# A change to a kernel

A Trainium2 kernel in raw Bass. Each change is traced through the code before it is run; then its result is given, and at the end why.

## The inputs

The reference program's inputs, by name, type and shape:

~~~text
x: float32 [1, 128, 256]
ctx_768: float32 [1, 12544, 192]
L0_xattn_Wq: float32 [256, 256]
L0_xattn_bq: float32 [256]
L0_xattn_Wk: float32 [192, 256]
L0_xattn_bk: float32 [256]
L0_xattn_Wv: float32 [192, 256]
L0_xattn_bv: float32 [256]
L0_xattn_W1: float32 [256, 512]
L0_xattn_b1: float32 [512]
L0_xattn_W2: float32 [512, 256]
L0_xattn_b2: float32 [256]
L0_attn_c_attn_w: float32 [256, 768]
L0_attn_c_attn_b: float32 [768]
L0_attn_c_proj_w: float32 [256, 256]
L0_attn_c_proj_b: float32 [256]
L0_ffn_Wg: float32 [256, 8]
L0_ffn_bg: float32 [8]
L0_ffn_W1: float32 [8, 256, 1024]
L0_ffn_b1: float32 [8, 1024]
L0_ffn_W2: float32 [8, 1024, 256]
L0_ffn_b2: float32 [8, 256]
L1_xattn_Wq: float32 [256, 1024]
L1_xattn_Wk: float32 [192, 1024]
L1_xattn_Wv: float32 [192, 1024]
L1_xattn_Wo: float32 [1024, 256]
L1_xattn_bo: float32 [256]
L1_attn_W: float32 [256, 256]
L1_ffn_router_kernel_DE: float32 [256, 8]
L1_ffn_kernel_gating_EDF: float32 [8, 256, 512]
L1_ffn_kernel_up_EDF: float32 [8, 256, 512]
L1_ffn_kernel_down_EFD: float32 [8, 512, 256]
~~~

## The kernel

This version passes the check below. Parts that the changes do not touch are left out, as marked.

~~~python
from contextlib import ExitStack
import concourse.bass as bass
from concourse import mybir
F32 = mybir.dt.float32
F16 = mybir.dt.float16
ALU = mybir.AluOpType
ACT = mybir.ActivationFunctionType
AX = mybir.AxisListType
P = 128
EPS = 1e-5
EXP_SHIFT = 8 * 0.6931471805599453
class Queue:
    def __init__(self, sem):
        self.sem, self.count, self.steps, self.known = sem, 0, [], {}
    def do(self, build):
        self.steps.append([build, None])
        return self
    def mark(self):
        assert self.steps[-1][1] is None
        self.count += 1
        self.steps[-1][1] = self.sem
        return (self.sem, self.count)
    def wait(self, *tokens):
        for sem, value in tokens:
            if self.known.get(sem.name, 0) < value:
                self.known[sem.name] = value
                self.steps.append([lambda e, s=sem, v=value: e.wait_ge(s, v), "wait"])
        return self
    def settle(self):
        token = self.mark()
        self.wait(token)
        return token
    def run(self, engine):
        for build, sem in self.steps:
            ins = build(engine)
            if sem is not None and sem != "wait":
                ins.then_inc(sem, 1)
class Landing:
    def __init__(self, sem):
        self.sem, self.total = sem, 0
    def load(self, queue, out, in_):
        self.total += 16
        queue.steps.append([lambda e, o=out, i=in_, s=self.sem: e.dma_start(o, i).then_inc(s, 16), "wait"])
        return (self.sem, self.total)
def perceiver_kernel(nc, d, out):
    _, N_TOK, D = d["x"].shape
    _, M, C = d["ctx_768"].shape
    H = 16
    NE = d["L0_ffn_Wg"].shape[1]
# ... lines 50 to 52 left out
    NT = M // P
    CH = 7
    NCH = NT // CH
    assert NT % CH == 0
    CW = CH * C
    VS = 32.0
    MAXC = 448
    MAXB = 2
    NMAX = M // (MAXC * MAXB)
    assert NMAX * MAXC * MAXB == M
    DIRECT = (2, 5, 8, 11)
    CB_ROW = C - P
    R_ROW, C_ROW, K_C = 64, 66, 68
    ctx = ExitStack()
    with ctx:
        def sb(name, shape, dt):
            return ctx.enter_context(nc.sbuf_tensor(name, shape, dt))
        def sem(name):
            return ctx.enter_context(nc.semaphore(name))
# ... lines 72 to 74 left out
        ctxT_c = sb("ctxT_c", [P, M], F16)
        q_all = sb("q_all", [P, 5, H * P], F16)
        q_a_hi, q_a_lo, q_b, q_c, q_m = (q_all[:, n, :] for n in range(5))
        scratch = q_all[:, :, :].rearrange("p a b -> p (a b)").bitcast(F32)
        p16 = sb("p16", [P, 4, 8 * P], F16)
        stage = sb("stage", [P, 2 * CW + 2 * CW], F32)
        ctx32 = stage[:, 0:2 * CW].rearrange("p (s n) -> p s n", s=2)
        ctx16 = stage[:, 2 * CW:4 * CW].bitcast(F16).rearrange("p (s t c) -> p s t c", s=2, t=CH)
        tail = stage[:, 4096:4 * CW]
        bias2 = tail[0:8, 0:D]
        wg = tail[:, 256:272].rearrange("p (a n) -> p a n", a=2)
        bias_rows = tail[0:8, 784:784 + D]
        wv16 = sb("wv16", [P, 4, 1024], F16)
        v16 = sb("v16", [P, 2, 8 * 130], F16)
        W = sb("W", [P, 9744], F32)
        x = sb("x_tok", [P, D], F32)
        xn = sb("xn", [P, D], F32)
        xnT = sb("xnT", [P, 2, P], F32)
        att = sb("att", [P, 1024], F32)
        ident = sb("ident", [P, P], F32)
        ident16 = sb("ident16", [P, P], F16)
# ... lines 96 to 102 left out
        ps = ctx.enter_context(nc.psum_tensor("ps", [P, 8, 512], F32))
        def row_select(n):
            return ident[0:8, n:n + 1].to_broadcast([8, P])
        pe, act, dve, pool, sp = (Queue(sem(f"{n}_done")) for n in ("pe", "act", "dve", "pool", "sp"))
        ld_x = Landing(sem("ld_x"))
        ld_bias = Landing(sem("ld_bias"))
        ld_w = Landing(sem("ld_w"))
        ld_w2 = Landing(sem("ld_w2"))
        ld_exp = [Landing(sem(f"ld_exp{n}")) for n in range(3)]
        ld_ctx = [Landing(sem(f"ld_ctx{n}")) for n in range(2)]
        ld_rows = Landing(sem("ld_rows"))
        st_out = Landing(sem("st_out"))
        def mm(out, lhsT, rhs, start, stop, **kw):
            pe.do(lambda e: e.matmul(out, lhsT, rhs, start=start, stop=stop, **kw))
        def tp(out, in_, idt):
            pe.do(lambda e: e.transpose(out, in_, idt))
        def copy(q, out, in_):
            if q is act:
                q.do(lambda e: e.copy(out, in_))
            else:
                q.do(lambda e: e.tensor_copy(out, in_))
        def tt(q, out, a, b, op):
            q.do(lambda e: e.tensor_tensor(out, a, b, op))
        def ts(q, out, a, s1, s2, op0, op1=None):
            if op1 is None:
                q.do(lambda e: e.tensor_scalar(out, a, s1, None, op0))
            else:
                q.do(lambda e: e.tensor_scalar(out, a, s1, s2, op0, op1))
        def reduce(out, in_, axis, op):
            return dve.do(lambda e: e.tensor_reduce(out, in_, axis, op))
        def reciprocal(out, in_):
            return dve.do(lambda e: e.reciprocal(out, in_))
        def exp(out, in_, scale=1.0):
            act.do(lambda e: e.activation(out, in_, ACT.Exp, scale=scale))
        def scaled(out, in_):
            act.do(lambda e: e.mul(out, in_, VS))
        def clear(out, value):
            dve.do(lambda e: e.memset(out, value))
        def gelu(out, in_, bias):
            act.do(lambda e: e.activation(out, in_, ACT.Gelu_apprx_tanh, bias=bias))
        def weigh(y, w):
            dve.do(lambda e: e.scalar_tensor_tensor(out=x[:, :], in0=y, scalar=w, in1=x[:, :],
                                                    op0=ALU.mult, op1=ALU.add))
        def bc(ap, axis, shape):
            return ap.unsqueeze(axis).to_broadcast(shape)
        def layernorm(ready, bank=0):
            stats, mv, rstd = small[:, 0:6], small[:, 6:8], small[:, 8:9]
            dve.wait(*ready)
            dve.do(lambda e: e.bn_stats(stats, x[:, :])).settle()
            dve.do(lambda e: e.bn_aggr(mv, stats)).settle()
            ts(dve, rstd, mv[:, 1:2], EPS, None, ALU.add)
            var_ready = dve.mark()
            pool.wait(var_ready)
            tt(pool, rstd, rstd, minus_half[:, :], ALU.pow)
            rstd_ready = pool.mark()
            dve.wait(rstd_ready)
            ts(dve, xn[:, :], x[:, :], mv[:, 0:1], rstd, ALU.subtract, ALU.mult)
            normed = dve.mark()
            pe.wait(normed)
            for i in range(2):
                tp(ps[:, bank, i * P:(i + 1) * P], xn[:, i * P:(i + 1) * P], ident[:, :])
            turned = pe.mark()
            act.wait(turned)
            copy(act, xnT[:, :, :], ps[:, bank, 0:2 * P].rearrange("p (a b) -> p a b", a=2))
            return act.mark()
        def residual(y, ready):
            dve.wait(ready)
            tt(dve, x[:, :], y, x[:, :], ALU.add)
            return dve.settle()
        def transpose_act(src, n, dst, ready, bank, idt=None):
            pe.wait(*ready)
            for i in range(n):
                tp(ps[:, bank + i // 4, (i % 4) * P:(i % 4 + 1) * P], src[:, i * P:(i + 1) * P], ident[:, :])
            turned = pe.mark()
            act.wait(turned)
            nb = -(-n // 4)
            w = min(n, 4) * P
            copy(act, dst.rearrange("p (b i) q -> p b (i q)", b=nb), ps[:, bank:bank + nb, 0:w])
            return act.mark()
# ... lines 182 to 196 left out
        for t, n, w in ((head16, 8, 16), (head64, 2, 64)):
            pool.do(lambda e, t=t, n=n, w=w: e.affine_select(
                out=t[:, :], in_=t[:, :], compare_op=ALU.is_ge, fill=0.0, base=w - 1,
                pattern=[[w, n]], channel_multiplier=-1))
        pool.do(lambda e: e.affine_select(out=lower[:, :, :], in_=lower[:, :, :], compare_op=ALU.is_ge,
                                          fill=0.0, base=-1, pattern=[[1, NE], [-1, NE]],
                                          channel_multiplier=0))
        constants = pool.mark()
        dve.do(lambda e: e.memset(ctxT_c[CB_ROW:P, :], 1.0))
        dve.do(lambda e: e.memset(q_c[CB_ROW:P, :], 0.0))
        dve.do(lambda e: e.memset(q_m[CB_ROW:P, :], 0.0))
        col_in = att[:, 0:P]
        dve.do(lambda e: e.memset(col_in, 0.0))
        blank = dve.mark()
        dve.wait(constants)
        copy(dve, ident16[:, :], ident[:, :])
        ident16_ready = dve.mark()
        x_in = ld_x.load(sp, x[:, :], d["x"][0])
        sp.wait(blank)
        CL, row = {}, 0
        for name, n in (("L0_xattn_bq", 2), ("L0_xattn_bk", 2), ("L0_xattn_bv", 2), ("L0_xattn_b1", 4),
                        ("L0_attn_c_attn_b", 4)):
            CL[name] = row
# ... lines 220 to 226 left out
        def col(name, i):
            return cols[:, CL[name] + i:CL[name] + i + 1]
        pe.wait(constants, biases_in)
        tp(ps[:, 7, 0:P], col_in, ident[:, :])
        turned = pe.mark()
        act.wait(turned)
        copy(act, cols[:, :], ps[:, 7, 0:P])
        cols_ready = act.mark()
        pe.wait(cols_ready)
        dve.wait(cols_ready)
        def wview(off, a, b):
            return W[:, off:off + a * b].rearrange("p (a b) -> p a b", a=a)
        def by_rows(region, a, n):
            return region[:, 0:a * n].rearrange("p (a n) -> p a n", a=a)
        def load_blocks(landing, region, src):
            a, n = src.shape[0] // P, src.shape[1]
            return landing.load(sp, by_rows(region, a, n), src.rearrange("(a p) n -> p a n", p=P))
        def load_split(landing, region, src):
            n = src.shape[1]
            landing.load(sp, region[:, 0:n], src[0:P, :])
            return landing.load(sp, region[0:CB_ROW, n:2 * n], src[P:C, :])
        class XA:
            pass
        L0 = XA()
        L0.dh, L0.hp, L0.mask, L0.scale = 16, 8, head16, 0.25
        L0.wq, L0.wk, L0.wkT = W[:, 0:512], W[:, 512:1024], W[:, 1024:1536]
        L0.wv = W[:, 1536:2048]
        L0.inner = H * L0.dh
        L0.rows = W[0:1, 0:1024]
        L1 = XA()
        L1.dh, L1.hp, L1.mask, L1.scale = 64, 2, head64, 0.125
        L1.wq, L1.wk, L1.wkT = W[:, 0:2048], W[:, 2048:4096], W[:, 4096:6144]
        L1.wv, L1.wo = stage[:, 0:2048], stage[:, 2048:4096]
        L1.inner = H * L1.dh
        L1.rows = stage[0:1, 0:1024]
        W1_OFF, W2_OFF = 2048, 3072
        CA_OFF = 4096
        cp = tail[:, 272:784].rearrange("p (a n) -> p a n", a=2)
        load_blocks(ld_w, L0.wq, d["L0_xattn_Wq"])
        l0_proj_in = load_split(ld_w, L0.wk, d["L0_xattn_Wk"])
        ctx_dram = d["ctx_768"][0].rearrange("(p t) c -> p (t c)", p=P)
        split_done = [None, None]
        read_done = [None, None]
        halves = {}
        HI_BANK, B_BANK, LO_BANK = (0, 1), (2, 3), 4
        def split_chunk(c):
            slot = c % 2
            if split_done[slot]:
                sp.wait(split_done[slot])
            landed = ld_ctx[slot].load(sp, ctx32[:, slot, :], ctx_dram[:, c * CW:(c + 1) * CW])
            whole = ctx32[:, slot, :].rearrange("p (t c) -> p t c", t=CH)
            hi, lo = ctx16[:, slot, :, 0:C], ctx16[:, slot, :, C:2 * C]
            act.wait(landed)
            if read_done[slot]:
                act.wait(read_done[slot])
            copy(act, hi, whole)
            hi_ready = act.mark()
            low = dve
            low.wait(landed, hi_ready)
            if read_done[slot]:
                low.wait(read_done[slot])
            tt(low, lo, whole, hi, ALU.subtract)
            halves[c] = split_done[slot] = low.mark()
        evac = {}
        def turn_chunk(c):
            slot = c % 2
            banks = (HI_BANK[c % 2], B_BANK[c % 2], LO_BANK)
            hi, b, lo = (ps[:, n, :].bitcast(F16) for n in banks)
            pe.wait(halves[c], ident16_ready)
            if c >= 2:
                pe.wait(*evac[c - 2][0:2])
            for t in range(CH):
                s = slice(t * P, (t + 1) * P)
                tp(hi[:, s], ctx16[:, slot, t, 0:P], ident16[:, :])
            hi_turned = pe.mark()
            for t in range(CH):
                s = slice(t * P, (t + 1) * P)
                tp(b[0:CB_ROW, s], ctx16[:, slot, t, P:C], ident16[:, :])
                tp(b[CB_ROW:P, s], ctx16[:, slot, t, C + P:2 * C], ident16[:, :])
            b_turned = pe.mark()
            if c >= 1:
                pe.wait(evac[c - 1][2])
            for t in range(CH):
                s = slice(t * P, (t + 1) * P)
                tp(lo[:, s], ctx16[:, slot, t, C:C + P], ident16[:, :])
            read_done[slot] = lo_turned = pe.mark()
            s, w = slice(c * CH * P, (c + 1) * CH * P), CH * P
            act.wait(hi_turned)
            copy(act, ctxT_a_hi[:, s], hi[:, 0:w])
            hi_out = act.mark()
            dve.wait(b_turned)
            copy(dve, ctxT_b[:, s], b[:, 0:w])
            b_out = dve.mark()
            dve.wait(lo_turned)
            copy(dve, ctxT_a_lo[:, s], lo[:, 0:w])
            lo_out = dve.mark()
            pool.wait(b_out, blank)
            copy(pool, ctxT_c[0:CB_ROW, s], ctxT_b[0:CB_ROW, s])
            evac[c] = (hi_out, b_out, lo_out, pool.mark())
        def split_wv(L, ready):
            n = L.inner
            wvA, wvB = L.wv[:, 0:n], L.wv[0:CB_ROW, n:2 * n]
            act.wait(ready)
            scaled(wvA, wvA)
            scaled(wvB, wvB)
            got = act.mark()
            dve.wait(got)
            copy(dve, wv16[:, 0, 0:n], wvA)
            copy(dve, wv16[0:CB_ROW, 2, 0:n], wvB)
            copy(dve, wv16[CB_ROW:P, 2, 0:n], wvB)
            dve.settle()
            tt(dve, wv16[:, 1, 0:n], wvA, wv16[:, 0, 0:n], ALU.subtract)
            tt(dve, wv16[0:CB_ROW, 3, 0:n], wvB, wv16[0:CB_ROW, 2, 0:n], ALU.subtract)
            for b in range(2):
                v4 = v_tile(L, b)
                clear(v4[:, :, L.dh:L.dh + 1], 1.0)
                clear(v4[:, :, L.dh + 1:L.dh + 2], 0.0)
            return dve.mark()
        def v_tile(L, b):
            w = 2 * L.dh + 2
            return v16[:, b, 0:8 * w].rearrange("p (h c) -> p h c", h=8)
        def fold_queries(L, wq_ready, bq, bk, xnT_ready, banks):
            nI = L.inner // P
            hp = L.hp
            wq, wkT = by_rows(L.wq, 2, L.inner), by_rows(L.wkT, nI, 256)
            wkA, wkB = L.wk[:, 0:L.inner], L.wk[0:CB_ROW, L.inner:2 * L.inner]
            qT = p16[:, 0, 0:2 * P].bitcast(F32)
            spread = p16[:, 1:3, :].rearrange("p a b -> p (a b)").bitcast(F32)[:, 0:hp * P].rearrange(
                "p (h q) -> p h q", h=hp)
            qbank = banks[0][2]
            pe.wait(wq_ready, constants, xnT_ready)
            wkT_out = []
            for i in range(0, nI, 2):
                bank = banks[(i // 2) % len(banks)][0]
                if i // 2 >= len(banks):
                    pe.wait(wkT_out[-len(banks)])
                for j in range(2):
                    tp(ps[:, bank, j * C:j * C + P], wkA[:, (i + j) * P:(i + j + 1) * P], ident[:, :])
                    tp(ps[:, bank, j * C + P:(j + 1) * C], wkB[:, (i + j) * P:(i + j + 1) * P],
                       ident[0:CB_ROW, 0:CB_ROW])
                turned = pe.mark()
                act.wait(turned)
                src = ps[:, bank, 0:2 * C].rearrange("p (j c) -> p j c", j=2)
                copy(act, wkT[:, i:i + 2, 0:C], src)
                copy(act, wkT[:, i:i + 2, C:256], src[:, :, P:C])
                wkT_out.append(act.mark())
                yield
            pe.wait(wkT_out[-1], xnT_ready)
            folded, q_free, spread_free, rows_in = [], None, None, None
            for i in range(nI):
                if q_free:
# ... lines 378 to 394 left out
                for j in range(0, hp, 4):
# ... lines 396 to 400 left out
                    if n >= len(banks):
                        pe.wait(folded[n - len(banks)])
                    rhs = spread[:, j:j + nh, :]
                    mm(ps[:, bank_a, 0:w], wkT[:, i, 0:P], rhs, True, True)
# ... lines 405 to 409 left out
                    s = slice((i * hp + j) * P, (i * hp + j + nh) * P)
                    act.wait(got)
                    copy(act, q_a_hi[:, s], ps[:, bank_a, 0:w])
                    copy(act, q_b[:, s], ps[:, bank_b, 0:w])
                    hi_ready = act.mark()
                    dve.wait(hi_ready)
                    tt(dve, q_a_lo[:, s], ps[:, bank_a, 0:w], q_a_hi[:, s], ALU.subtract)
                    tt(dve, q_c[0:CB_ROW, s], ps[0:CB_ROW, bank_b, 0:w], q_b[0:CB_ROW, s], ALU.subtract)
                    copy(dve, q_m[0:CB_ROW, s], q_b[0:CB_ROW, s])
                    if bk:
                        chi, clo = (att[0:1, n * 256:(n + 1) * 256].bitcast(F16) for n in range(2))
                        if rows_in:
                            dve.wait(rows_in)
                        copy(dve, chi, ps[0:1, bank_c, 0:w])
                        dve.settle()
# ... lines 425 to 427 left out
                    if bk:
                        sp.wait(done)
                        for q in (q_c, q_m):
                            for r, part in ((C_ROW, chi), (C_ROW + 1, clo)):
# ... lines 432 to 434 left out
            if rows_in:
                pe.wait(rows_in)
            L.folded = folded[-1]
        def attend(L, q_free=()):
            mpart = small[:, 64:64 + H * (len(DIRECT) + 1)].rearrange("p (h s) -> p h s", h=H)
            mx = small[:, 192:192 + H]
            BLK = MAXC * MAXB
# ... lines 442 to 445 left out
            taken = [L.folded] * 4
            total_copied = 0
            rows_in = []
            def shift_rows(g):
                m = mx[:, 8 * g:8 * g + 8]
                reduce(m, mpart[:, 8 * g:8 * g + 8, :], AX.X, ALU.max).settle()
                ts(dve, m, m, -1.0, EXP_SHIFT, ALU.mult, ALU.add)
                shift_ready = dve.mark()
                n = (8 * g + 8) * NMAX % 4
                pe.wait(shift_ready, left[n])
                for j in range(8):
                    tp(ps[0:1, 2 * n + j // 4, (j % 4) * P:(j % 4 + 1) * P], m[:, j:j + 1], ident[:, :])
                turned = pe.mark()
                hi, lo = (L.rows[:, k * 512:(k + 1) * 512].bitcast(F16) for k in range(2))
                row = ps[0:1, 2 * n:2 * n + 2, :].rearrange("p a b -> p (a b)")
                dve.wait(turned, *rows_in)
                copy(dve, hi, row)
                dve.settle()
                tt(dve, lo, row, hi, ALU.subtract)
                left[n] = dve.mark()
                sp.wait(left[n])
                for k, part in enumerate((hi, lo)):
                    landed = ld_rows.load(sp, q_c[R_ROW + k:R_ROW + k + 1, 1024 * g:1024 * (g + 1)], part)
                return landed
            for h in range(H):
                hs = slice(h * P, (h + 1) * P)
                n_copied, n_direct = 0, 0
                for s in range(NMAX):
                    half = (h * NMAX + s) % 4
                    if left[half]:
                        pe.wait(left[half])
                    for b in range(MAXB):
                        k0 = (s * MAXB + b) * MAXC
# ... lines 479 to 509 left out
                    tt(dve, running[:, 0:w], running[:, 0:w], running[:, w:2 * w], ALU.max)
                    dve.settle()
                reduce(mpart[:, h, n_direct:n_direct + 1], running[:, 0:w], AX.X, ALU.max).settle()
                if h % 8 == 7:
                    rows_in.append(shift_rows(h // 8))
            dh, vw = L.dh, 2 * L.dh + 2
            per_bank = 512 // vw if dh == 64 else 8
            V_BANK, O_BANK = 4, 5
            gw = 8 * dh
            def out_cols(h):
                o = (h % per_bank) * vw
                return ps[:, O_BANK + h // per_bank, o:o + vw]
# ... lines 522 to 524 left out
            p_free = [None, None]
            pe.wait(L.wv_ready, *left)
            act.wait(*taken)
            S_BANKS = (0, 1, 2, 3) if L is L1 else (0, 1, 2, 3, 6, 7)
            att_ready = None
            for g in range(2):
                pe.wait(rows_in[g])
                pending = None
                for t in range(NT + 1):
                    if t < NT:
                        b = t % 2
# ... lines 536 to 549 left out
                        for j in range(2):
                            bank = S_BANKS[unit % len(S_BANKS)]
                            unit += 1
                            if bank in sc_free:
                                pe.wait(sc_free[bank])
                            for n, (key, q, wv) in enumerate(terms):
                                rhs = q[0:key.shape[0], g * 1024 + j * 512:g * 1024 + (j + 1) * 512]
# ... lines 557 to 565 left out
                            if j == 0:
# ... lines 567 to 572 left out
                                v_free = dve.mark()
                            dve.wait(exped)
                            tt(dve, plo, ps[:, bank, :], phi, ALU.subtract)
                            sc_free[bank] = low = dve.mark()
                    if pending is not None:
                        pb, pready, pt = pending
                        pe.wait(*pready)
                        if pt == 0 and att_ready:
# ... lines 581 to 605 left out
                    tt(dve, a, a, bc(i, 2, [P, nh, dh]), ALU.mult)
                att_ready = dve.settle()
            return (att_ready,)
        split_chunk(0)
        xnT_ready = layernorm((x_in,), 5)
        steps = fold_queries(L0, l0_proj_in, "L0_xattn_bq", "L0_xattn_bk", xnT_ready, ((5, 6, 7),))
        for c in range(NCH):
            if c + 1 < NCH:
                split_chunk(c + 1)
            if c == 1:
                load_split(ld_w2, L0.wv, d["L0_xattn_Wv"])
                load_blocks(ld_w2, W[:, W1_OFF:], d["L0_xattn_W1"])
                load_blocks(ld_w2, W[:, W2_OFF:], d["L0_xattn_W2"])
# ... lines 619 to 621 left out
        for _ in steps:
            pass
        L0.wv_ready = split_wv(L0, l0_rest_in)
        EXPERT0 = (stage[:, 0:4096], W[:, 5632:9728], W[:, 0:4096])
        def load_expert0(e, *free):
            region = EXPERT0[e % 3]
            sp.wait(*free)
            load_blocks(ld_exp[e % 3], region[:, 0:2048], d["L0_ffn_W1"][e])
            return load_blocks(ld_exp[e % 3], region[:, 2048:4096], d["L0_ffn_W2"][e])
        chunks_read = (halves[NCH - 1], halves[NCH - 2], halves[NCH - 3], read_done[0], read_done[1])
        sp.wait(*chunks_read)
        dve.wait(*chunks_read)
        clear(bias_rows, 0.0)
        sp.wait(dve.settle())
        BR = {}
        for n, (name, lo_, w) in enumerate((("L0_xattn_b2", 0, D), ("L0_attn_c_attn_b", 2 * D, D),
# ... lines 638 to 645 left out
        loaded = [load_expert0(0), load_expert0(1)]
        pe.wait(*evac[NCH - 2], *evac[NCH - 1])
        att_ready = attend(L0)
        attT = scratch[:, 0:2 * P].rearrange("p (a q) -> p a q", a=2)
# ... lines 650 to 654 left out
        turned = pe.mark()
        dve.wait(turned)
        for i in range(2):
            ts(dve, attT[:, i, :], ps[:, 0, i * P:(i + 1) * P], col("L0_xattn_bv", i), None, ALU.add)
        ready = dve.mark()
        pe.wait(ready)
        w1, w2 = wview(W1_OFF, 2, 512), wview(W2_OFF, 4, D)
        for f in range(4):
            for a in range(2):
                mm(ps[:, 1, f * P:(f + 1) * P], w1[:, a, f * P:(f + 1) * P], attT[:, a, :], a == 0, a == 1)
        ready = pe.mark()
        dve.wait(ready)
        for f in range(4):
            ts(dve, hT[:, f, :], ps[:, 1, f * P:(f + 1) * P], col("L0_xattn_b1", f), 0.0, ALU.add, ALU.max)
        ready = dve.mark()
        pe.wait(ready)
        for f in range(4):
            mm(ps[:, 2, 0:D], hT[:, f, :], w2[:, f, :], f == 0, False)
# ... lines 673 to 675 left out
        xnT_ready = layernorm(())
# ... lines 677 to 681 left out
        prob = scratch[:, 2816:2816 + 2048].rearrange("p (h q) -> p h q", h=H)
        pe.wait(xnT_ready)
        for n in range(4):
            for a in range(2):
# ... lines 686 to 714 left out
        def by4(t):
            return t.rearrange("p (b j) -> p b j", b=4)
# ... lines 717 to 722 left out
        exped = act.mark()
        dve.wait(exped)
        reduce(tot, prob, AX.X, ALU.add).settle()
        reciprocal(tot, tot).settle()
        pe.wait(exped)
        for h in range(H):
            tp(ps[:, h // 4, (h % 4) * P:(h % 4 + 1) * P], prob[:, h, :], ident[:, :])
        turned = pe.mark()
        act.wait(turned)
        copy(act, probT[:, 0:8, :].rearrange("p (b j) q -> p b (j q)", b=2), ps[:, 0:2, :])
        t1 = act.mark()
        dve.wait(turned)
        copy(dve, probT[:, 8:16, :].rearrange("p (b j) q -> p b (j q)", b=2), ps[:, 2:4, :])
        t2 = dve.mark()
# ... lines 737 to 739 left out
        ready = pe.mark()
        dve.wait(ready)
        tt(dve, att[:, 0:D].rearrange("p (h d) -> p h d", h=H), ps[:, 4, 0:D].rearrange("p (h d) -> p h d", h=H),
           bc(tot, 2, [P, H, 16]), ALU.mult)
        ready = dve.mark()
# ... lines 745 to 749 left out
        x_ready = residual(ps[:, 6, 0:D], pe.mark())
        def gate(logits, ready, second_softmax):
            pr, w, mxe, tot = small[:, 240:248], small[:, 248:256], small[:, 256:257], small[:, 257:258]
            rank = small[:, 264:272]
            grid, eq = small[:, 272:336], small[:, 336:400]
            g3, q3 = (t.rearrange("p (e j) -> p e j", e=NE) for t in (grid, eq))
            dve.wait(ready)
            reduce(mxe, logits, AX.X, ALU.max).settle()
            ts(dve, pr, logits, mxe, None, ALU.subtract)
# ... lines 759 to 797 left out
        xnT_ready = layernorm(())
        pe.wait(xnT_ready)
        for a in range(2):
            mm(ps[:, 1, 0:NE], xnT[:, a, :], wg[:, a, :], a == 0, False)
# ... lines 802 to 814 left out
        NF = F0 // P
        hT2 = [scratch[:, 2048 * 0 + 1024 * n:1024 * (n + 1)].rearrange("p (f q) -> p f q", f=NF) for n in range(2)]
        h_free, y_free, hidden = [None, None], [None, None], [None, None]
        def hidden0(e_):
            b = e_ % 2
            w1 = by_rows(EXPERT0[e_ % 3][:, 0:2048], 2, F0)
            pe.wait(loaded[e_])
            if hidden[b]:
                pe.wait(hidden[b])
            for k in range(NF // 4):
                bank = 2 + 2 * b + k
                for j in range(4):
                    f = 4 * k + j
                    for a in range(2):
                        mm(ps[:, bank, j * P:(j + 1) * P], w1[:, a, f * P:(f + 1) * P], xnT[:, a, :], a == 0, a == 1)
                summed = pe.mark()
                act.wait(summed)
                if h_free[b]:
                    act.wait(h_free[b])
                for j in range(4):
                    gelu(hT2[b][:, 4 * k + j, :], ps[:, bank, j * P:(j + 1) * P], col("L0_ffn_b1", e_ * NF + 4 * k + j))
            hidden[b] = act.mark()
        def down0(e_):
            b = e_ % 2
            w2 = by_rows(EXPERT0[e_ % 3][:, 2048:4096], NF, D)
            pe.wait(hidden[b])
            if y_free[b]:
                pe.wait(y_free[b])
            for f in range(NF):
                mm(ps[:, 6 + b, 0:D], hT2[b][:, f, :], w2[:, f, :], f == 0, f == NF - 1)
            y = pe.mark()
            h_free[b] = y
            dve.wait(y)
            weigh(ps[:, 6 + b, 0:D], w_e[:, e_:e_ + 1])
            y_free[b] = dve.settle()
        for e_ in range(NE + 1):
            if e_ < NE:
                hidden0(e_)
            if e_:
                down0(e_ - 1)
                done = h_free[(e_ - 1) % 2]
                if e_ + 2 < NE:
                    loaded.append(load_expert0(e_ + 2, done))
                elif e_ + 2 == NE:
                    sp.wait(done)
                    load_blocks(ld_w, L1.wq, d["L1_xattn_Wq"])
                    l1_proj_in = load_split(ld_w, L1.wk, d["L1_xattn_Wk"])
                elif e_ + 1 == NE:
                    sp.wait(done)
                    load_split(ld_w2, L1.wv, d["L1_xattn_Wv"])
                    l1_wv_in = load_blocks(ld_w2, L1.wo, d["L1_xattn_Wo"])
        x_ready = y_free[(NE - 1) % 2]
        xnT_ready = layernorm(())
        dve.do(lambda e: e.memset(q_c[CB_ROW:P, :], 0.0))
        dve.do(lambda e: e.memset(q_m[CB_ROW:P, :], 0.0)).settle()
        act.wait((dve.sem, dve.count))
        for _ in fold_queries(L1, l1_proj_in, None, None, xnT_ready, ((2, 3, 4), (5, 6, 7))):
            pass
        L1.wv_ready = split_wv(L1, l1_wv_in)
        EXPERT1 = (W[:, 0:3072], W[:, 3072:6144], W[:, 6656:9728])
        wa, wr = by_rows(W[:, 6144:6656], 2, D), by_rows(W[:, 9728:], 2, NE)
        def load_expert1(e, *free):
            region = EXPERT1[e % 3]
            sp.wait(*free)
            load_blocks(ld_exp[e % 3], region[:, 0:1024], d["L1_ffn_kernel_gating_EDF"][e])
            load_blocks(ld_exp[e % 3], region[:, 1024:2048], d["L1_ffn_kernel_up_EDF"][e])
            return load_blocks(ld_exp[e % 3], region[:, 2048:3072], d["L1_ffn_kernel_down_EFD"][e])
        sp.wait(L1.folded)
        load_blocks(ld_bias, W[:, 6144:6656], d["L1_attn_W"])
        gate_in = load_blocks(ld_bias, W[:, 9728:], d["L1_ffn_router_kernel_DE"])
# ... lines 885 to 895 left out
        xnT_ready = layernorm(())
        prob, mask = scratch[:, 0:128], scratch[:, 128:256]
        mx, tot, vac, spr = small[:, 16:17], small[:, 17:18], small[:, 18:19], small[:, 19:20]
        wsum = small[:, 20:22]
        pe.wait(xnT_ready)
        for a in range(2):
            mm(ps[:, 1, 0:P], xnT[:, a, :], xnT[:, a, :], a == 0, a == 1)
# ... lines 903 to 947 left out
        xnT_ready = layernorm(())
        pe.wait(xnT_ready, gate_in)
        for a in range(2):
            mm(ps[:, 1, 0:NE], xnT[:, a, :], wr[:, a, :], a == 0, a == 1)
        w_e = gate(ps[:, 1, 0:NE], pe.mark(), True)
        fuse = [scratch[:, 1024 * n:1024 * n + NF1 * P].rearrange("p (f q) -> p f q", f=NF1) for n in range(2)]
        sig = [scratch[:, 1024 * n + 512:1024 * n + 512 + NF1 * P] for n in range(2)]
        h_free, y_free, fused = [None, None], [None, None], [None, None]
        def hidden1(e_):
# ... lines 957 to 969 left out
            act.wait(made[0])
            if fused[b]:
                act.wait(fused[b])
            exp(sig[b], gp, scale=-1.0)
            exped = act.mark()
            dve.wait(exped)
            ts(dve, sig[b], sig[b], 1.0, None, ALU.add)
            dve.settle()
            reciprocal(sig[b], sig[b]).settle()
            tt(dve, sig[b], gp, sig[b], ALU.mult)
            dve.settle()
            dve.wait(made[1])
            if h_free[b]:
                dve.wait(h_free[b])
# ... lines 984 to 998 left out
        for e_ in range(NE + 1):
            if e_ < NE:
                hidden1(e_)
            if e_:
                down1(e_ - 1)
                if e_ + 2 < NE:
                    loaded.append(load_expert1(e_ + 2, h_free[(e_ - 1) % 2]))
        sp.wait(y_free[(NE - 1) % 2])
        sp.wait(st_out.load(sp, out[0], x[:, :]))
        block = ctx.enter_context(nc.Block())
        block.tensor(pe.run)
# ... lines 1010 to 1013 left out
_OUTS = [((1, 128, 256), "float32")]
def kernel(**inputs):
# ... lines 1016 to 1021 left out
    for name in inputs:
        a = _np.ascontiguousarray(inputs[name])
        arrays[f"in_{name}_dram"] = a
        args[name] = nc.dram_tensor(f"in_{name}_dram", a.shape, _mybir.dt.from_np(a.dtype), kind="ExternalInput").ap()
    shape, dtype = _OUTS[0]
    out = nc.dram_tensor("out_0_dram", shape, _mybir.dt.from_np(_np.dtype(dtype)), kind="ExternalOutput").ap()
# ... lines 1028 to 1031 left out
~~~

## The check

Each version is built for the chip and then run in the instruction-level simulator with its race detector on. The run must end, and the outputs must be finite and agree with the reference within bounds. A version can fail by a data race, a semaphore race, a deadlock, NaN or inf, wrong values, a read of memory that it has not written, or a refusal by the build. The simulator fills memory that was never written with NaN and refuses most reads of bytes that still belong to an earlier tile.

## Change 1, to the kernel above

~~~diff
--- before.py
+++ after.py
@@ -1,4 +1,5 @@
 from contextlib import ExitStack
+import numpy as np
 import concourse.bass as bass
 from concourse import mybir
 F32 = mybir.dt.float32
@@ -9,6 +10,7 @@
 P = 128
 EPS = 1e-5
 EXP_SHIFT = 8 * 0.6931471805599453
+ONES16 = float(np.array([0x3C003C00], np.uint32).view(np.float32)[0])
 class Queue:
     def __init__(self, sem):
         self.sem, self.count, self.steps, self.known = sem, 0, [], {}
@@ -77,9 +79,9 @@
         q_a_hi, q_a_lo, q_b, q_c, q_m = (q_all[:, n, :] for n in range(5))
         scratch = q_all[:, :, :].rearrange("p a b -> p (a b)").bitcast(F32)
         p16 = sb("p16", [P, 4, 8 * P], F16)
-        stage = sb("stage", [P, 2 * CW + 2 * CW], F32)
-        ctx32 = stage[:, 0:2 * CW].rearrange("p (s n) -> p s n", s=2)
-        ctx16 = stage[:, 2 * CW:4 * CW].bitcast(F16).rearrange("p (s t c) -> p s t c", s=2, t=CH)
+        stage = sb("stage", [P, 4 * CW], F32)
+        ctx16 = [stage[:, n * CW:(n + 1) * CW].bitcast(F16).rearrange("p (t c) -> p t c", t=CH)
+                 for n in range(4)]
         tail = stage[:, 4096:4 * CW]
         bias2 = tail[0:8, 0:D]
         wg = tail[:, 256:272].rearrange("p (a n) -> p a n", a=2)
@@ -87,6 +89,7 @@
         wv16 = sb("wv16", [P, 4, 1024], F16)
         v16 = sb("v16", [P, 2, 8 * 130], F16)
         W = sb("W", [P, 9744], F32)
+        ctx32 = [W[:, 5632 + n * CW:5632 + (n + 1) * CW] for n in range(3)]
         x = sb("x_tok", [P, D], F32)
         xn = sb("xn", [P, D], F32)
         xnT = sb("xnT", [P, 2, P], F32)
@@ -109,7 +112,7 @@
         ld_w = Landing(sem("ld_w"))
         ld_w2 = Landing(sem("ld_w2"))
         ld_exp = [Landing(sem(f"ld_exp{n}")) for n in range(3)]
-        ld_ctx = [Landing(sem(f"ld_ctx{n}")) for n in range(2)]
+        ld_ctx = [Landing(sem(f"ld_ctx{n}")) for n in range(3)]
         ld_rows = Landing(sem("ld_rows"))
         st_out = Landing(sem("st_out"))
         def mm(out, lhsT, rhs, start, stop, **kw):
@@ -134,12 +137,12 @@
             return dve.do(lambda e: e.reciprocal(out, in_))
         def exp(out, in_, scale=1.0):
             act.do(lambda e: e.activation(out, in_, ACT.Exp, scale=scale))
-        def scaled(out, in_):
-            act.do(lambda e: e.mul(out, in_, VS))
-        def clear(out, value):
-            dve.do(lambda e: e.memset(out, value))
+        def clear(q, out, value):
+            q.do(lambda e: e.memset(out, value))
         def gelu(out, in_, bias):
             act.do(lambda e: e.activation(out, in_, ACT.Gelu_apprx_tanh, bias=bias))
+        def silu(out, in_):
+            act.do(lambda e: e.activation(out, in_, ACT.Silu))
         def weigh(y, w):
             dve.do(lambda e: e.scalar_tensor_tensor(out=x[:, :], in0=y, scalar=w, in1=x[:, :],
                                                     op0=ALU.mult, op1=ALU.add))
@@ -201,10 +204,11 @@
         pool.do(lambda e: e.affine_select(out=lower[:, :, :], in_=lower[:, :, :], compare_op=ALU.is_ge,
                                           fill=0.0, base=-1, pattern=[[1, NE], [-1, NE]],
                                           channel_multiplier=0))
-        constants = pool.mark()
-        dve.do(lambda e: e.memset(ctxT_c[CB_ROW:P, :], 1.0))
-        dve.do(lambda e: e.memset(q_c[CB_ROW:P, :], 0.0))
-        dve.do(lambda e: e.memset(q_m[CB_ROW:P, :], 0.0))
+        constants = pool.settle()
+        for t in (q_c, q_m):
+            pool.do(lambda e, t=t: e.memset(t[CB_ROW:P, :].bitcast(F32), 0.0))
+        pool.do(lambda e: e.memset(ctxT_c[CB_ROW:P, :].bitcast(F32), ONES16))
+        rows_blank = pool.settle()
         col_in = att[:, 0:P]
         dve.do(lambda e: e.memset(col_in, 0.0))
         blank = dve.mark()
@@ -212,7 +216,7 @@
         copy(dve, ident16[:, :], ident[:, :])
         ident16_ready = dve.mark()
         x_in = ld_x.load(sp, x[:, :], d["x"][0])
-        sp.wait(blank)
+        sp.wait(blank, rows_blank)
         CL, row = {}, 0
         for name, n in (("L0_xattn_bq", 2), ("L0_xattn_bk", 2), ("L0_xattn_bv", 2), ("L0_xattn_b1", 4),
                         ("L0_attn_c_attn_b", 4)):
@@ -265,31 +269,27 @@
         load_blocks(ld_w, L0.wq, d["L0_xattn_Wq"])
         l0_proj_in = load_split(ld_w, L0.wk, d["L0_xattn_Wk"])
         ctx_dram = d["ctx_768"][0].rearrange("(p t) c -> p (t c)", p=P)
-        split_done = [None, None]
-        read_done = [None, None]
-        halves = {}
+        landed, halves = {}, {}
+        turned = {}
         HI_BANK, B_BANK, LO_BANK = (0, 1), (2, 3), 4
+        def load_chunk(c):
+            if c >= 3:
+                sp.wait(halves[c - 3])
+            landed[c] = ld_ctx[c % 3].load(sp, ctx32[c % 3], ctx_dram[:, c * CW:(c + 1) * CW])
         def split_chunk(c):
-            slot = c % 2
-            if split_done[slot]:
-                sp.wait(split_done[slot])
-            landed = ld_ctx[slot].load(sp, ctx32[:, slot, :], ctx_dram[:, c * CW:(c + 1) * CW])
-            whole = ctx32[:, slot, :].rearrange("p (t c) -> p t c", t=CH)
-            hi, lo = ctx16[:, slot, :, 0:C], ctx16[:, slot, :, C:2 * C]
-            act.wait(landed)
-            if read_done[slot]:
-                act.wait(read_done[slot])
+            whole = ctx32[c % 3].rearrange("p (t c) -> p t c", t=CH)
+            hi, lo = ctx16[c % 4][:, :, 0:C], ctx16[c % 4][:, :, C:2 * C]
+            act.wait(landed[c])
+            if c >= 4:
+                act.wait(turned[c - 4])
             copy(act, hi, whole)
             hi_ready = act.mark()
-            low = dve
-            low.wait(landed, hi_ready)
-            if read_done[slot]:
-                low.wait(read_done[slot])
-            tt(low, lo, whole, hi, ALU.subtract)
-            halves[c] = split_done[slot] = low.mark()
+            dve.wait(landed[c], hi_ready)
+            tt(dve, lo, whole, hi, ALU.subtract)
+            halves[c] = dve.mark()
         evac = {}
         def turn_chunk(c):
-            slot = c % 2
+            c16 = ctx16[c % 4]
             banks = (HI_BANK[c % 2], B_BANK[c % 2], LO_BANK)
             hi, b, lo = (ps[:, n, :].bitcast(F16) for n in banks)
             pe.wait(halves[c], ident16_ready)
@@ -297,19 +297,19 @@
                 pe.wait(*evac[c - 2][0:2])
             for t in range(CH):
                 s = slice(t * P, (t + 1) * P)
-                tp(hi[:, s], ctx16[:, slot, t, 0:P], ident16[:, :])
+                tp(hi[:, s], c16[:, t, 0:P], ident16[:, :])
             hi_turned = pe.mark()
             for t in range(CH):
                 s = slice(t * P, (t + 1) * P)
-                tp(b[0:CB_ROW, s], ctx16[:, slot, t, P:C], ident16[:, :])
-                tp(b[CB_ROW:P, s], ctx16[:, slot, t, C + P:2 * C], ident16[:, :])
+                tp(b[0:CB_ROW, s], c16[:, t, P:C], ident16[:, :])
+                tp(b[CB_ROW:P, s], c16[:, t, C + P:2 * C], ident16[:, :])
             b_turned = pe.mark()
             if c >= 1:
                 pe.wait(evac[c - 1][2])
             for t in range(CH):
                 s = slice(t * P, (t + 1) * P)
-                tp(lo[:, s], ctx16[:, slot, t, C:C + P], ident16[:, :])
-            read_done[slot] = lo_turned = pe.mark()
+                tp(lo[:, s], c16[:, t, C:C + P], ident16[:, :])
+            turned[c] = lo_turned = pe.mark()
             s, w = slice(c * CH * P, (c + 1) * CH * P), CH * P
             act.wait(hi_turned)
             copy(act, ctxT_a_hi[:, s], hi[:, 0:w])
@@ -320,32 +320,36 @@
             dve.wait(lo_turned)
             copy(dve, ctxT_a_lo[:, s], lo[:, 0:w])
             lo_out = dve.mark()
-            pool.wait(b_out, blank)
+            pool.wait(b_out)
             copy(pool, ctxT_c[0:CB_ROW, s], ctxT_b[0:CB_ROW, s])
             evac[c] = (hi_out, b_out, lo_out, pool.mark())
         def split_wv(L, ready):
             n = L.inner
             wvA, wvB = L.wv[:, 0:n], L.wv[0:CB_ROW, n:2 * n]
-            act.wait(ready)
-            scaled(wvA, wvA)
-            scaled(wvB, wvB)
-            got = act.mark()
-            dve.wait(got)
-            copy(dve, wv16[:, 0, 0:n], wvA)
-            copy(dve, wv16[0:CB_ROW, 2, 0:n], wvB)
-            copy(dve, wv16[CB_ROW:P, 2, 0:n], wvB)
-            dve.settle()
-            tt(dve, wv16[:, 1, 0:n], wvA, wv16[:, 0, 0:n], ALU.subtract)
-            tt(dve, wv16[0:CB_ROW, 3, 0:n], wvB, wv16[0:CB_ROW, 2, 0:n], ALU.subtract)
+            pool.wait(ready)
+            ts(pool, wvA, wvA, VS, None, ALU.mult)
+            pool.settle()
+            copy(pool, wv16[:, 0, 0:n], wvA)
+            pool.settle()
+            tt(pool, wv16[:, 1, 0:n], wvA, wv16[:, 0, 0:n], ALU.subtract)
+            pool.settle()
+            ts(pool, wvB, wvB, VS, None, ALU.mult)
+            pool.settle()
+            copy(pool, wv16[0:CB_ROW, 2, 0:n], wvB)
+            pool.settle()
+            tt(pool, wv16[0:CB_ROW, 3, 0:n], wvB, wv16[0:CB_ROW, 2, 0:n], ALU.subtract)
+            pool.settle()
+            copy(pool, wv16[CB_ROW:P, 2, 0:n], wvB)
+            pool.settle()
             for b in range(2):
                 v4 = v_tile(L, b)
-                clear(v4[:, :, L.dh:L.dh + 1], 1.0)
-                clear(v4[:, :, L.dh + 1:L.dh + 2], 0.0)
-            return dve.mark()
+                clear(pool, v4[:, :, L.dh:L.dh + 1], 1.0)
+                clear(pool, v4[:, :, L.dh + 1:L.dh + 2], 0.0)
+            return pool.mark()
         def v_tile(L, b):
             w = 2 * L.dh + 2
             return v16[:, b, 0:8 * w].rearrange("p (h c) -> p h c", h=8)
-        def fold_queries(L, wq_ready, bq, bk, xnT_ready, banks):
+        def fold_queries(L, wq_ready, bq, bk, get_xnT, banks, wk_banks):
             nI = L.inner // P
             hp = L.hp
             wq, wkT = by_rows(L.wq, 2, L.inner), by_rows(L.wkT, nI, 256)
@@ -354,12 +358,14 @@
             spread = p16[:, 1:3, :].rearrange("p a b -> p (a b)").bitcast(F32)[:, 0:hp * P].rearrange(
                 "p (h q) -> p h q", h=hp)
             qbank = banks[0][2]
-            pe.wait(wq_ready, constants, xnT_ready)
+            pe.wait(wq_ready, constants)
+            if L is L0:
+                pe.wait(get_xnT())
             wkT_out = []
             for i in range(0, nI, 2):
-                bank = banks[(i // 2) % len(banks)][0]
-                if i // 2 >= len(banks):
-                    pe.wait(wkT_out[-len(banks)])
+                bank = wk_banks[(i // 2) % len(wk_banks)]
+                if i // 2 >= len(wk_banks):
+                    pe.wait(wkT_out[-len(wk_banks)])
                 for j in range(2):
                     tp(ps[:, bank, j * C:j * C + P], wkA[:, (i + j) * P:(i + j + 1) * P], ident[:, :])
                     tp(ps[:, bank, j * C + P:(j + 1) * C], wkB[:, (i + j) * P:(i + j + 1) * P],
@@ -371,7 +377,7 @@
                 copy(act, wkT[:, i:i + 2, C:256], src[:, :, P:C])
                 wkT_out.append(act.mark())
                 yield
-            pe.wait(wkT_out[-1], xnT_ready)
+            pe.wait(wkT_out[-1], get_xnT())
             folded, q_free, spread_free, rows_in = [], None, None, None
             for i in range(nI):
                 if q_free:
@@ -446,27 +452,29 @@
             taken = [L.folded] * 4
             total_copied = 0
             rows_in = []
-            def shift_rows(g):
+            def shift_rows(g, banks, *free):
                 m = mx[:, 8 * g:8 * g + 8]
                 reduce(m, mpart[:, 8 * g:8 * g + 8, :], AX.X, ALU.max).settle()
                 ts(dve, m, m, -1.0, EXP_SHIFT, ALU.mult, ALU.add)
                 shift_ready = dve.mark()
-                n = (8 * g + 8) * NMAX % 4
-                pe.wait(shift_ready, left[n])
+                pe.wait(shift_ready, *free)
                 for j in range(8):
-                    tp(ps[0:1, 2 * n + j // 4, (j % 4) * P:(j % 4 + 1) * P], m[:, j:j + 1], ident[:, :])
+                    tp(ps[0:1, banks[j // 4], (j % 4) * P:(j % 4 + 1) * P], m[:, j:j + 1], ident[:, :])
                 turned = pe.mark()
                 hi, lo = (L.rows[:, k * 512:(k + 1) * 512].bitcast(F16) for k in range(2))
-                row = ps[0:1, 2 * n:2 * n + 2, :].rearrange("p a b -> p (a b)")
-                dve.wait(turned, *rows_in)
-                copy(dve, hi, row)
+                dve.wait(turned, L.wv_ready, *rows_in)
+                for k, bank in enumerate(banks):
+                    copy(dve, hi[:, 512 * k:512 * (k + 1)], ps[0:1, bank, :])
                 dve.settle()
-                tt(dve, lo, row, hi, ALU.subtract)
-                left[n] = dve.mark()
-                sp.wait(left[n])
+                for k, bank in enumerate(banks):
+                    s = slice(512 * k, 512 * (k + 1))
+                    tt(dve, lo[:, s], ps[0:1, bank, :], hi[:, s], ALU.subtract)
+                out = dve.mark()
+                sp.wait(out)
                 for k, part in enumerate((hi, lo)):
                     landed = ld_rows.load(sp, q_c[R_ROW + k:R_ROW + k + 1, 1024 * g:1024 * (g + 1)], part)
-                return landed
+                rows_in.append(landed)
+                return out
             for h in range(H):
                 hs = slice(h * P, (h + 1) * P)
                 n_copied, n_direct = 0, 0
@@ -510,11 +518,13 @@
                     tt(dve, running[:, 0:w], running[:, 0:w], running[:, w:2 * w], ALU.max)
                     dve.settle()
                 reduce(mpart[:, h, n_direct:n_direct + 1], running[:, 0:w], AX.X, ALU.max).settle()
-                if h % 8 == 7:
-                    rows_in.append(shift_rows(h // 8))
+                if h == 8:
+                    n = (h + 1) * NMAX % 4
+                    left[n] = shift_rows(0, (MAXB * n, MAXB * n + 1), left[n])
             dh, vw = L.dh, 2 * L.dh + 2
             per_bank = 512 // vw if dh == 64 else 8
             V_BANK, O_BANK = 4, 5
+            ROW_BANKS = (O_BANK, 7)
             gw = 8 * dh
             def out_cols(h):
                 o = (h % per_bank) * vw
@@ -525,11 +535,11 @@
             p_free = [None, None]
             pe.wait(L.wv_ready, *left)
             act.wait(*taken)
-            S_BANKS = (0, 1, 2, 3) if L is L1 else (0, 1, 2, 3, 6, 7)
+            S_BANKS = (0, 1, 2, 3) if L is L1 else (0, 1, 2, 3, 6)
             att_ready = None
             for g in range(2):
+                pending = None
                 pe.wait(rows_in[g])
-                pending = None
                 for t in range(NT + 1):
                     if t < NT:
                         b = t % 2
@@ -574,6 +584,8 @@
                             dve.wait(exped)
                             tt(dve, plo, ps[:, bank, :], phi, ALU.subtract)
                             sc_free[bank] = low = dve.mark()
+                    if g == 0 and t == 1:
+                        pe.wait(shift_rows(1, ROW_BANKS))
                     if pending is not None:
                         pb, pready, pt = pending
                         pe.wait(*pready)
@@ -606,13 +618,18 @@
                     tt(dve, a, a, bc(i, 2, [P, nh, dh]), ALU.mult)
                 att_ready = dve.settle()
             return (att_ready,)
+        for c in range(3):
+            load_chunk(c)
         split_chunk(0)
+        split_chunk(1)
         xnT_ready = layernorm((x_in,), 5)
-        steps = fold_queries(L0, l0_proj_in, "L0_xattn_bq", "L0_xattn_bk", xnT_ready, ((5, 6, 7),))
+        steps = fold_queries(L0, l0_proj_in, "L0_xattn_bq", "L0_xattn_bk", lambda: xnT_ready, ((5, 6, 7),), (5,))
         for c in range(NCH):
-            if c + 1 < NCH:
-                split_chunk(c + 1)
-            if c == 1:
+            if c + 2 < NCH:
+                split_chunk(c + 2)
+            if c + 3 < NCH:
+                load_chunk(c + 3)
+            if c == 4:
                 load_split(ld_w2, L0.wv, d["L0_xattn_Wv"])
                 load_blocks(ld_w2, W[:, W1_OFF:], d["L0_xattn_W1"])
                 load_blocks(ld_w2, W[:, W2_OFF:], d["L0_xattn_W2"])
@@ -628,10 +645,10 @@
             sp.wait(*free)
             load_blocks(ld_exp[e % 3], region[:, 0:2048], d["L0_ffn_W1"][e])
             return load_blocks(ld_exp[e % 3], region[:, 2048:4096], d["L0_ffn_W2"][e])
-        chunks_read = (halves[NCH - 1], halves[NCH - 2], halves[NCH - 3], read_done[0], read_done[1])
+        chunks_read = (halves[NCH - 1], turned[NCH - 1])
         sp.wait(*chunks_read)
         dve.wait(*chunks_read)
-        clear(bias_rows, 0.0)
+        clear(dve, bias_rows, 0.0)
         sp.wait(dve.settle())
         BR = {}
         for n, (name, lo_, w) in enumerate((("L0_xattn_b2", 0, D), ("L0_attn_c_attn_b", 2 * D, D),
@@ -850,6 +867,11 @@
         for e_ in range(NE + 1):
             if e_ < NE:
                 hidden0(e_)
+            else:
+                steps = fold_queries(L1, l1_proj_in, None, None, lambda: xnT_ready,
+                                     ((2, 3, 4), (5, 6, 7)), (0, 1))
+                for _ in range(L1.inner // P // 2):
+                    next(steps)
             if e_:
                 down0(e_ - 1)
                 done = h_free[(e_ - 1) % 2]
@@ -865,10 +887,10 @@
                     l1_wv_in = load_blocks(ld_w2, L1.wo, d["L1_xattn_Wo"])
         x_ready = y_free[(NE - 1) % 2]
         xnT_ready = layernorm(())
-        dve.do(lambda e: e.memset(q_c[CB_ROW:P, :], 0.0))
-        dve.do(lambda e: e.memset(q_m[CB_ROW:P, :], 0.0)).settle()
-        act.wait((dve.sem, dve.count))
-        for _ in fold_queries(L1, l1_proj_in, None, None, xnT_ready, ((2, 3, 4), (5, 6, 7))):
+        clear(dve, q_c[CB_ROW:P, :].bitcast(F32), 0.0)
+        clear(dve, q_m[CB_ROW:P, :].bitcast(F32), 0.0)
+        act.wait(dve.settle())
+        for _ in steps:
             pass
         L1.wv_ready = split_wv(L1, l1_wv_in)
         EXPERT1 = (W[:, 0:3072], W[:, 3072:6144], W[:, 6656:9728])
@@ -970,14 +992,8 @@
             act.wait(made[0])
             if fused[b]:
                 act.wait(fused[b])
-            exp(sig[b], gp, scale=-1.0)
-            exped = act.mark()
-            dve.wait(exped)
-            ts(dve, sig[b], sig[b], 1.0, None, ALU.add)
-            dve.settle()
-            reciprocal(sig[b], sig[b]).settle()
-            tt(dve, sig[b], gp, sig[b], ALU.mult)
-            dve.settle()
+            silu(sig[b], gp)
+            dve.wait(act.mark())
             dve.wait(made[1])
             if h_free[b]:
                 dve.wait(h_free[b])
~~~

### Trace

1. Hunks in order.
 - ONES16 constant added.
 - `stage` becomes four fp16 slots `ctx16[0..3]`. `ctx32` becomes three fp32 slots at W 5632 and up. `ld_ctx` has three semaphores.
 - `scaled` goes, `clear` takes a queue, and `silu` is added.
 - The memsets of q_c, q_m and ctxT_c rows move to pool, with `rows_blank`.
 - `load_chunk` is split from `split_chunk`. `turned` and `landed` are dicts.
 - `split_wv` moves to pool.
 - `fold_queries` takes `get_xnT` and `wk_banks`.
 - `shift_rows(g, banks, *free)` is called at h == 8 and inside the g = 0 loop. S_BANKS for L0 loses bank 7.
 - L1's weight transposes move into the expert loop, in banks 0 and 1.
 - `hidden1` uses Silu.

2. Sizes. CB_ROW = 64 is consistent with C = 192, so CW = 1344. `ctx32` ends at 5632 + 4032 = 9664, below 9744. Each `ctx16` slot is 1344 fp32 = 2688 fp16 = 7 * 384. `stage` is unchanged at 4 * CW. No SBUF growth.

3. Chunk loads. `load_chunk(c)` waits `halves[c - 3]`. That DVE mark follows `dve.wait(landed[c], hi_ready)`, so ACT's read of the slot and both waits on that landing semaphore are behind it. Chunk 3 reuses slot 0 and semaphore 0 after `halves[0]`. Trip c = 0 runs `split_chunk(2)` and `load_chunk(3)`, and both `landed[2]` and `halves[0]` exist. Trip c = 2 runs `split_chunk(4)`, which needs `turned[0]`, set in trip 0. The last trips skip by the guards. Each wait points to an item queued earlier, so this part has no cycle.

4. fp16 slots. `act.wait(turned[c - 4])` guards the hi write. DVE's lo write waits `hi_ready`, which lies after it. `chunks_read` holds `turned[NCH - 1]`, and matmuls and transposes complete in program order on TensorE, so all earlier slots have been read before `stage` is overwritten. Expert 1's load into W 5632:9728 waits `halves[NCH - 1]`, the last read of `ctx32`. The name `turned` is rebound to a token only after `attend(L0)`, when `turn_chunk` has no more calls in the printed lines.

5. Blank rows. Do the q_c and q_m rows reach PE before pool has cleared them? PE waits `*evac[NCH - 1]`, which includes a pool mark after `rows_blank = pool.settle()`. SP waits `rows_blank` before its row DMAs. ONES16 is the fp32 whose halves are 0x3C00, fp16 1.0. Covered.

6. `split_wv` on pool. Every dependent step has `pool.settle()`, which covers the warning in the Trainium skill's GPSIMD reference that consecutive Pool instructions are not a barrier between cores. All operands are SBUF. The copy from partitions 0:64 to 64:128 starts at legal partition numbers. The Trainium skill gives no refusal for it. For L1, can pool overwrite v16 or wv16 while L0 still reads them? Pool passed `pool.wait(var_ready)` in the preceding layernorms, and DVE was then beyond L0's attention, having waited on PE. L1.rows overlaps L1.wv in `stage`, and `dve.wait(turned, L.wv_ready, *rows_in)` orders that.

7. `shift_rows`. If M is 14 * 896, the call at h == 8 gives n = 126 % 4 = 2, banks 4 and 5, guarded by `left[2]`, and `left[2]` is renewed. Any NMAX gives the same scheme, since n is the next half used. The second call uses banks 5 and 7 at t == 1. PE has already waited `*left`, L0's S_BANKS has no 7, and the first output matmul is issued only after `pe.wait(shift_rows(1, ROW_BANKS))`. The DMA writes q_c columns 1024:2048 while g = 0 reads 0:1024, and g = 1 waits `rows_in[1]`. DVE waits only for work queued before, so no cycle appears.

8. L1 early fold, SBUF side. With NE = 8 (widths of `pr` and `w`), expert 7 uses `EXPERT0[1]`, W 5632:9728. The new ACT copies fill wkT at W 4096:6144, which overlaps expert 7's W1 columns 5632:6144. Is W1 still being read? ACT waits the PE mark of the transposes, queued behind hidden0(7)'s matmuls, so W1 has been read. W2 is at 7680:9728, apart. wq and wk replace expert 5 after `done`. `l1_proj_in` is assigned at e_ = 6. The lambda yields the new `xnT_ready` on resumption.

9. L1 early fold, PSUM side. `wk_banks = (0, 1)` and nI = 8, so i = 0, 2, 4, 6 take banks 0, 1, 0, 1. At i = 4 PE waits `wkT_out[-2]`, the first copy. At i = 6 the list has three entries, so `wkT_out[-2]` is the i = 2 copy. The ACT copies at i = 4 (bank 0) and i = 6 (bank 1) are not yet awaited by PE. The generator stands at the fourth `yield`, and `pe.wait(wkT_out[-1], get_xnT())` is queued only when it resumes.

10. What follows on PE before resumption? `down0(7)` waits `hidden[1]`, an ACT mark from hidden0(7), queued before the wkT copies, and `y_free[1]`, a DVE mark. Then comes `layernorm(())` with default bank 0: `pe.wait(normed)` followed by `tp(ps[:, bank, i * P:(i + 1) * P], ...)`, writing ps[:, 0, 0:256]. The i = 4 ACT copies read ps[:, 0, 0:384].

11. Does `normed` carry ACT's progress by another route? DVE in `down0(7)` waits only `y`, a PE mark. Layernorm gets an empty `ready`. Pool waits `var_ready`, a DVE mark. SP does nothing at e_ = 8. None of these waits on an ACT count as high as the i = 4 copy. The ACT copy and the PE rewrite of bank 0 are thus unordered by any semaphore. Before the change the whole fold ran after layernorm, in banks 2 and 5, and PE waited the last copy on going on. In time the copies probably finish well before layernorm, so values may be right, but nothing enforces it. The Trainium skill's PSUM page also makes two engines on one bank and quadrant at once a collision.

12. Remaining: `silu(sig[b], gp)` is followed by `dve.wait(act.mark())`. Values agree with x / (1 + exp(-x)). The rest of hidden1 is partly left out, as are parts of fold_queries; the printed fold lines show all waits up to the yield.

13. Weighing. Slots, pool work and row banks close. The one open pair is ACT reading bank 0 at i = 4 against layernorm's PE transposes into bank 0. It is missing on every schedule in the ordering sense, so the race detector is expected to report it. The remaining doubt is whether it flags a pair far apart in time. The forecast is a data race on PSUM.

Verdict before the run: it fails with a data race (chance of passing: 17 in 100).

### Result

The version failed with a data race.

~~~text
PsumBankConflict: PSUM bank conflict (core 0): PE WRITE(ps) and the earlier Activation READ(ps) both use PSUM bank 0, partitions 0-31, and nothing orders them: the earlier instruction is Activation instruction #1062 and engine PE is only synchronized with Activation instructions through #1060.
Prior Instruction I-18541 : ACT TensorCopy out=[dt.float32@W_set+5312:[[9744, 128], [256, 2], [1, 64]]] in=[dt.float32@ps_set+128:[[4096, 128], [192, 2], [1, 64]]]  update:S[act_done]++1
Current Instruction I-8655 :  PE Matmult wait:S[dve_done]>=1163 out=[dt.float32@ps_set:[[4096, 128], [1, 128]]] in=[dt.float32@ident_set:[[128, 128], [1, 128]], dt.float32@xn_set:[[256, 128], [1, 128]]] start_tensor_calc=True stop_tensor_calc=True is_transpose=True tile_size=(128, 128) tile_position=(0, 0) 
~~~

## Trying a fix

Steps 9 to 11 found this fault. The prior read is the i = 4 copy: W offset 5312 is wkT block 4's columns 192 to 255, and ps+128 is bank 0. PE is synchronized with ACT only through #1060, short of #1062, when layernorm's transpose starts. PE needs the last wkT copy's token before layernorm.

~~~diff
--- before.py
+++ after.py
@@ -886,4 +886,5 @@
                     load_split(ld_w2, L1.wv, d["L1_xattn_Wv"])
                     l1_wv_in = load_blocks(ld_w2, L1.wo, d["L1_xattn_Wo"])
+        pe.wait((act.sem, act.count))
         x_ready = y_free[(NE - 1) % 2]
         xnT_ready = layernorm(())
~~~

After down0(7), act.count is the mark of the i = 6 copy, because down0 queues nothing on ACT. Waiting for it orders all reads of banks 0 and 1 before layernorm writes bank 0. Those copies wait only for earlier PE transposes, so no cycle arises, and the early fold stays. The risk is a fault this one hid: pool's L1 split_wv, L1's row banks, or Silu in the partly printed hidden1. The printed waits there look complete. Chance of passing: 83 in 100.

The patched version passed the check.

The run confirms that the added wait orders the bank 0 reads before layernorm; the patched version was not run on a chip. It cures the fault and keeps the early fold. "PE needs the last wkT copy's token" overstates it: the i = 4 mark suffices. What it gives up is the overlap of the i = 6 copies with layernorm's transposes. `wk_banks` of `(1,)` would be another place to mend (not run).

## Why change 1 failed

The rule is that accesses of two engines to one PSUM bank and quadrant must be ordered; here, layernorm's PE write after ACT's i = 4 read. The message applies it, and the Trainium skill's PSUM page gives the ground: two engines on one bank and quadrant at once collide. In the passing kernel the same `layernorm(())` preceded the whole fold. On a chip the copy would likely finish during the `down0` and layernorm chain, but nothing enforces it (not run).

The trace in hindsight. The forecast was right, and for the right cause. Steps 9 to 11 decided it, and the message and the patched version's run bear them out. One side remark is wrong: step 11 puts the whole earlier fold in banks 2 and 5, but only its weight transposes are shown to keep to those two, since the call passed `((2, 3, 4), (5, 6, 7))` and `qbank = banks[0][2]` is bank 4. The verdict does not rest on it. The banks of step 7's first call rest on an assumed M, and step 8's expert numbers and columns on NE = 8 inferred from `gate`. Step 13's doubt about a pair far apart in time did not matter here: the message gives missing order as its ground ("nothing orders them") and no times. The patched version keeps the pool, slot and row-bank changes, so those passed this check too, which settles nothing about a chip.

To carry over. When a generator's early part is moved ahead of other work, list the waits that stand after the `yield` at which it stops. Then check each PSUM bank whose last access it leaves unawaited against what every other engine does in that bank before it resumes, default arguments such as `bank=0` included.
